# A change to a kernel

A Trainium2 kernel in raw Bass. Each change is traced through the code before it is run; then its result is given, and at the end why.

## The inputs

The reference program's inputs, by name, type and shape:

~~~text
L0_attn_x: float32 [8, 2048, 512]
L0_attn_log_A: float32 [512, 64]
L0_attn_B_param: float32 [512, 64]
L0_attn_C: float32 [512, 64]
L0_attn_D: float32 [512]
L0_ffn_ln_g: float32 [512]
L0_ffn_ln_b: float32 [512]
L0_ffn_w_qkv_l: float32 [512, 1536]
L0_ffn_w_out_l: float32 [512, 512]
L0_ffn_null_q: float32 [512]
L0_ffn_rt_q: float32 [1, 512]
L0_ffn_rt_kv: float32 [1, 512]
L0_ffn_rms_g: float32 [512]
L0_ffn_w_q_h: float32 [512, 512]
L0_ffn_w_kv_h: float32 [512, 8, 128]
L0_ffn_null_kv: float32 [2, 8, 64]
L0_ffn_w_out_h: float32 [512, 512]
~~~

## The kernel

This version passes the check below. Parts that the changes do not touch are left out, as marked.

~~~python
from contextlib import ExitStack
import numpy as np
import concourse.bass as bass
import concourse.mybir as mybir
F32 = mybir.dt.float32
I32 = mybir.dt.int32
U32 = mybir.dt.uint32
BF16 = mybir.dt.bfloat16
F32R = mybir.dt.float32r
ALU = mybir.AluOpType
ACT = mybir.ActivationFunctionType
AX_X = mybir.AxisListType.X
AX_XY = mybir.AxisListType.XY
P = 128
BATCH, SEQ, DIM, STATE = 8, 2048, 512, 64
HEADS, DH = 8, 64
HDH = HEADS * DH
QKV = 3 * HDH
WIN = 64
PAIRS = HEADS // 2
CHUNK = P
NCH = SEQ // CHUNK
TILES = BATCH * NCH
KC = DIM // P
# ... lines 25 to 27 left out
NQ, NKV = 512, 1024
# ... lines 29 to 35 left out
def open_tensors(nc, ctx, dtype=F32):
    def sb(name, shape, dt=dtype):
        return ctx.enter_context(nc.sbuf_tensor(name, shape, dt))
    def ps(name, shape, dt=dtype):
        return ctx.enter_context(nc.psum_tensor(name, shape, dt))
    def sem(name):
        return ctx.enter_context(nc.semaphore(name))
# ... lines 43 to 59 left out
def prepare_phase(nc, x, log_A, B_param, C, D, keep, kpad, first_group, cb_wide, new_sem, spent):
# ... lines 61 to 63 left out
    with ExitStack() as ctx:
        sb, ps, _ = open_tensors(nc, ctx)
# ... lines 66 to 72 left out
        raw = sb("raw", [P, 3, 2, P])
# ... lines 74 to 101 left out
        with nc.Block() as block:
            @block.sync
            def _(sp):
                for n, a in enumerate((log_A, B_param, C)):
                    rows = a.rearrange("(h p two) n -> p h (two n)", p=P, two=2)
# ... lines 107 to 119 left out
            def _(pool):
# ... lines 121 to 129 left out
            def _(pe):
# ... lines 131 to 146 left out
            def _(act):
# ... lines 148 to 165 left out
            def _(v):
# ... lines 167 to 210 left out
    step(nc.vector.scalar_tensor_tensor(out=mean[:, :], in0=sums[:, :, 1], scalar=float(rest), in1=sums[:, :, 0],
                                        op0=ALU.mult, op1=ALU.add))
# ... lines 213 to 216 left out
    step(nc.vector.scalar_tensor_tensor(out=tmp[:, :], in0=sums[:, :, 1], scalar=float(rest), in1=sums[:, :, 0],
                                        op0=ALU.mult, op1=ALU.add))
    step(nc.vector.tensor_reduce(tmp2[:, :], bn[:, :, :, 2::3], AX_XY, ALU.add))
    step(nc.vector.scalar_tensor_tensor(out=tmp[:, :], in0=tmp[:, :], scalar=P / 2, in1=tmp2[:, :],
                                        op0=ALU.mult, op1=ALU.add))
# ... lines 222 to 228 left out
def conv_homes(sb):
    cols = NCH * BATCH
# ... lines 231 to 244 left out
def conv_phase(nc, x, keep, kpad, x2, homes, xg, first_in, x2_out, load_weights, new_sem, spent):
# ... lines 246 to 248 left out
    with ExitStack() as ctx:
        sb, ps, _ = open_tensors(nc, ctx)
# ... lines 251 to 275 left out
        with nc.Block() as block:
            @block.sync
            def _(sp):
# ... lines 279 to 301 left out
            def _(v):
                HALF = SUB // 2
                def normalise(g, sub, it, par, h):
                    src = xg[g % 2][:, :, :, columns(sub * SUB + h * HALF, HALF)].rearrange("p c b d -> p b c d")
                    dst = xn[par][:, h * HALF:(h + 1) * HALF, :]
                    nc.vector.tensor_tensor(dst.rearrange("p d (b c) -> p b c d", c=NCH), src, spread(mean[:, :], [NCH, BATCH], [1, NCH], [0, HALF]),
                                            ALU.subtract).then_inc(norm_step, 1)
                    v.wait_ge(norm_step, it * 2 + h + 1)
                    nc.vector.tensor_tensor(dst, dst, by_column(rstd), ALU.mult).then_inc(normed, 1)
# ... lines 311 to 375 left out
            def _(act):
# ... lines 377 to 381 left out
                def keep_tails(it):
                    wait(act, states_summed, it * 2)
                    for h in range(2):
                        act.wait_ge(tails_turned, it * 2 + h + 1)
                        nc.scalar.activation(tail[:, 4 * h:4 * h + 4, :], ps_tail[:, 4 * h:4 * h + 4, :],
                                             ACT.Identity).then_inc(tails_made, 1)
# ... lines 388 to 392 left out
                def turn_toep(it):
                    act.wait_ge(toep_in, it * 16 + 16)
                    nc.scalar.activation(toep[it % 2][:, :, :], toep_back[:, :, ::-1], ACT.Identity).then_inc(toep_made, 1)
# ... lines 396 to 413 left out
            def _(pool):
# ... lines 415 to 429 left out
            def _(pe):
# ... lines 431 to 451 left out
                def make_y(it, par):
                    pe.wait_ge(toep_made, it + 1)
                    pe.wait_ge(scanned, it + 1)
                    for h in range(2):
# ... lines 456 to 462 left out
                        for i in range(4):
                            for f in pair:
                                q, mine = f % 2 * 4 + i, slice(f // 2 * STATE, (f // 2 + 1) * STATE)
# ... lines 466 to 481 left out
def light_weights_phase(nc, raws, raw_in, w, x2, last_group, x2_out, spent):
    with ExitStack() as ctx:
        sb, ps, sem = open_tensors(nc, ctx)
        g_col, b_col, null_row, raw_rt, raw, raw_o = raws
# ... lines 486 to 491 left out
        made, hi_made, dve = (sem(f"lw_{n}") for n in "made hi dve".split())
# ... lines 493 to 497 left out
        with nc.Block() as block:
            @block.gpsimd
            def _(pool):
# ... lines 501 to 503 left out
            def _(sp):
                for c in range(NCH):
                    store_chunk(sp, x2, last_group, x2_out, DIM // P - 1, c)
                for stored in x2_out:
                    sp.wait_ge(stored, 16 * NCH // 4 * (DIM // P))
            @block.tensor
            def _(pe):
# ... lines 511 to 522 left out
            def _(v):
                v.wait_ge(raw_in, RAWS_IN)
                nc.vector.tensor_scalar(g_q[:, :], g_col[:, :], DH ** -0.5, None, ALU.mult).then_inc(dve, 1)
# ... lines 526 to 540 left out
                nc.vector.tensor_tensor(w["out_lo"][:, :, :], raw_o[:, :, :], w["out_hi"][:, :, :].bitcast(F32),
                                        ALU.subtract).then_inc(dve, 1)
                nc.vector.tensor_reduce(rt_mean[:, :], raw_rt, AX_X, ALU.add).then_inc(dve, 1)
                v.wait_ge(dve, RT_SUM)
                nc.vector.tensor_scalar(rt_mean[:, :], rt_mean[:, :], 1.0 / DIM, None, ALU.mult).then_inc(dve, 1)
# ... lines 546 to 553 left out
            def _(act):
# ... lines 555 to 561 left out
                nc.scalar.activation(w["out_hi"][:, :, :], raw_o[:, :, :], ACT.Identity).then_inc(hi_made, 1)
ROUTES = 2
NULL_COLS = 72
ROWS = ROUTES * BATCH
QB, KVB = NQ // P, NKV // P
RING = 8
GT = 4
FIRST = 8
LOOK = 5
STAT_AT = ((0, 1), (2,), (3, 4), (5,))
SLOTS = 6
PER_SEQ = NCH // GT * SLOTS
BIG_BIT = 30
GROUP = GT * P
def product(nc, out, left, right, first=True, last=True):
    (lh, ll), (rh, rl) = left, right
    nc.tensor.matmul(out, lh, rh, start=first, stop=False)
    nc.tensor.matmul(out, lh, rl, start=False, stop=False)
    return nc.tensor.matmul(out, ll, rh, start=False, stop=last)
# ... lines 581 to 592 left out
def light_phase(nc, x2, out, w, keep, s_all, cut, ahead, tables):
# ... lines 594 to 596 left out
    with ExitStack() as ctx:
        sb, ps, sem = open_tensors(nc, ctx)
# ... lines 599 to 618 left out
        xt_hi = sb("l_xt_hi", [P, KC, RING * P], F32R)
        xt_lo = sb("l_xt_lo", [P, KC, RING * P], F32R)
# ... lines 621 to 634 left out
        ps_s = ps("l_ps_s", [P, 2, PAIRS, 2 * P])
# ... lines 636 to 665 left out
        SIDE, MAIN, BOTH = slice(0, WIN), slice(WIN, WIN + P), slice(0, WIN + P)
        def key_runs(j, win):
            at, end = j % RING * P, RING * P
# ... lines 669 to 706 left out
        def rounds(g, j, b):
            if not isinstance(g, int):
                first = j // 2 * 3 + j % 2 * 2
# ... lines 710 to 726 left out
        with nc.Block() as block:
            @block.sync
            def _(sp):
# ... lines 730 to 737 left out
                for slot in range(SLOTS):
                    sp.dma_start(ahead[:, slot, :], x2_t[FIRST + slot]).then_inc(ahead_in[slot], 16)
                sp.wait_ge(x_normed, 1)
                sp.dma_start(xin[:, 0, :], x2_t[2]).then_inc(x_in[0], 16)
                def body(g, j, live, b, routing=False):
# ... lines 743 to 757 left out
                    if not routing:
                        for slot, k in tiles_ahead(j, b):
# ... lines 760 to 762 left out
                            sp.dma_start(ahead[:, slot, :], x2_t[b * PER_SEQ + (FIRST + k + SLOTS)]).then_inc(ahead_in[slot], 16)
# ... lines 764 to 767 left out
            def _(pe):
# ... lines 769 to 776 left out
                def unit(bank, what, made):
                    kind, n, group = what
                    tokens = slice(group % 2 * GROUP, (group % 2 + 1) * GROUP)
                    for k in range(KC):
                        if kind == "v":
                            mine = slice(tokens.start + n * P, tokens.start + (n + 1) * P)
# ... lines 783 to 799 left out
                def scores(j):
                    t = (j - 7) % NCH
                    for pair in range(PAIRS):
                        for h, win in ((0, 0), (1, 1), (0, 1), (1, 0)):
                            rows = slice(h * DH, (h + 1) * DH)
# ... lines 805 to 818 left out
                def turn_side(j):
                    for n in range(HEADS):
                        side, cols = prob[j % 2][:, n // PAIRS, n % PAIRS, SIDE], slice(n * WIN, (n + 1) * WIN)
# ... lines 822 to 835 left out
                pe.wait_ge(zeroed, ZEROED)
# ... lines 837 to 875 left out
                    nc.tensor.matmul(ps_d[:, 0:COLS], tables["before"], tables["equal_c"], start=True, stop=True)
# ... lines 877 to 882 left out
                    nc.tensor.matmul(ps_d[:, 0:COLS], tables["before"], tables["chosen"], start=True, stop=True)
# ... lines 884 to 961 left out
            def _(act):
# ... lines 963 to 967 left out
                def keep_xt(g, j):
                    wait(act, xt_made, g + 1)
                    nc.scalar.activation(xt_hi[:, :, j % RING * P:(j % RING + 1) * P],
                                         ps_c[:, :].rearrange("p (k t) -> p k t", k=KC), ACT.Identity).then_inc(xt_hi_kept, 1)
# ... lines 972 to 974 left out
                def keep_unit(bank, what, kept):
                    if what[0] == "v":
                        nc.scalar.activation(unit_target(what), bank[:, :], ACT.Identity).then_inc(kept, 1)
# ... lines 978 to 980 left out
                act.wait_ge(zeroed, ZEROED)
# ... lines 982 to 1009 left out
                def body(g, j, live, b, routing=False):
# ... lines 1011 to 1029 left out
                    if live(9):
                        wait(act, o_made, g - 8)
                        nc.scalar.activation(at_hi[:, :, :].rearrange("p k t -> p (k t)"), ps_d[:, :],
                                             ACT.Identity).then_inc(o_hi_kept, 1)
                    if live(7):
                        exps(g, (j - 7) % NCH, 0)
                    if live(8):
                        wait(act, main1_made, g - 7)
                        nc.scalar.activation(pt_main[:, 1, :, :].rearrange("p a q -> p (a q)"), ps_a[:, :],
                                             ACT.Identity).then_inc(main1_kept, 1)
# ... lines 1040 to 1049 left out
            def _(v):
                nc.vector.memset(wall[:, :], -1e30).then_inc(zeroed, 1)
                nc.vector.memset(dots[:, :, :].rearrange("p r n -> p (r n)"), 0.0).then_inc(zeroed, 1)
                nc.vector.memset(pt_side[:, :, :, :].rearrange("p h a q -> p (h a q)"), 0.0).then_inc(zeroed, 1)
                nc.vector.memset(val_side[:, :, :].rearrange("p r n -> p (r n)"), 0.0).then_inc(zeroed, 1)
                v.wait_ge(zeroed, ZEROED)
                def keep_xt_lo(g, j):
                    mine = slice(j % RING * P, (j % RING + 1) * P)
                    wait(v, xt_hi_kept, g + 1)
                    nc.vector.tensor_tensor(xt_lo[:, :, mine], ps_c[:, :].rearrange("p (k t) -> p k t", k=KC),
                                            xt_hi[:, :, mine].bitcast(F32), ALU.subtract).then_inc(xt_kept, 1)
                def keep_unit(bank, what, kept):
                    if what[0] == "v":
                        nc.vector.tensor_copy(unit_target(what), bank[:, :]).then_inc(kept, 1)
# ... lines 1064 to 1074 left out
                def squares(first, n, halves, at):
                    step, mean = stat_chain(at), keep["mean2"][:, columns(first, n)]
                    dev, var, square = dev_var[:, 0, 0:n], dev_var[:, 1, 0:n], square_all[:, :, 0:n]
                    wait(v, bn_made, first + n)
# ... lines 1079 to 1117 left out
                def look_ahead(j, b, which):
                    for slot, k in tiles_ahead(j, b)[which:which + 1]:
                        wait(v, ahead_in[slot], b * (16 * NCH // GT) + 16 * (j // GT + 2))
                        nc.vector.bn_stats(bn[:, j // GT % 2, slot, :], ahead[:, slot, :]).then_inc(bn_made, 1)
                        routing_dots(ahead[:, slot, :], dots_before(j, b, k), [dots[:, r, k:k + 1] for r in range(ROUTES)])
                        if k == PER_SEQ - 1:
                            first = b * PER_SEQ + FIRST
# ... lines 1125 to 1131 left out
                def step(ins, at=None):
# ... lines 1133 to 1135 left out
                    v.wait_ge(r_step, r_steps if at is None else at + r_steps)
# ... lines 1137 to 1167 left out
                def between():
                    groups = LOOK * NCH // GT
                    first = TILES - SLOTS
# ... lines 1171 to 1306 left out
                def body(g, j, live, b, routing=False):
# ... lines 1308 to 1335 left out
                    if live(9):
                        wait(v, o_hi_kept, g - 8)
                        nc.vector.tensor_tensor(at_lo[:, :, :].rearrange("p k t -> p (k t)"), ps_d[:, :],
                                                at_hi[:, :, :].bitcast(F32).rearrange("p k t -> p (k t)"),
                                                ALU.subtract).then_inc(o_kept, 1)
# ... lines 1341 to 1370 left out
            def _(pool):
# ... lines 1372 to 1379 left out
                pool.wait_ge(zeroed, ZEROED)
                def body(g, j, live, b, routing=False):
# ... lines 1382 to 1389 left out
                    if live(7):
                        t = (j - 7) % NCH
                        wait(pool, inv_made, g - 6)
                        for h in range(2):
                            mine = prob[t % 2][:, h, :, :]
# ... lines 1395 to 1407 left out
                steps(pool, body, make_tables)
def heavy_weights(nc, ctx, rms_g, w_q, w_kv, null_kv, w_out, null_q, w):
    sb, _, sem = open_tensors(nc, ctx)
# ... lines 1411 to 1417 stand in the diff
        sem(f"hw_{n}") for n in ("loaded", "null_in", "zeroed", "g_q", "hi", "lo", "null_hi"))
    LOADS, NULLS = 3, 5
# ... lines 1420 to 1430 stand in the diff
        sp.dma_start(raw_q[:, :, :], w_q.rearrange("(k p) n -> p k n", p=P)).then_inc(loaded, 16)
        sp.dma_start(raw_kv[:, :, :, :, :].rearrange("p k h w d -> p k (h w d)"),
                     w_kv.rearrange("(k p) h n -> p k (h n)", p=P)).then_inc(loaded, 16)
        sp.dma_start(w["out"][:, :, :], w_out.rearrange("(k p) n -> p k n", p=P)).then_inc(null_in, 16)
        for half in range(2):
            sp.dma_start(raw_null[half * DH:(half + 1) * DH, :], null_kv[0].rearrange("h d -> d h"),
                         allow_slow_non_contiguous=True).then_inc(null_in, 16)
        for row, src in ((w["null_v"][:, :], null_kv[1]), (w["null_row"][:, :], null_q)):
# ... lines 1439 to 1451 stand in the diff
            nc.scalar.activation(g_q[:, :], g_col[:, :], ACT.Identity, scale=DH ** -0.5).then_inc(g_q_made, 1)
            act.wait_ge(g_q_made, 1)
        for hi, _, raw, scale in parts(k):
            last = nc.scalar.activation(hi, raw, ACT.Identity, scale=scale[:, k:k + 1])
# ... lines 1456 to 1464 stand in the diff
            last = nc.vector.scalar_tensor_tensor(out=lo, in0=raw, scalar=scale[:, k:k + 1], in1=hi.bitcast(F32),
                                                  op0=ALU.mult, op1=ALU.subtract)
        return last
    return on_sync, on_gpsimd, on_scalar, nulls_on_scalar, on_vector
def routing_phase(nc, tables, keep, lists, weights):
    HI = max(QB, KVB)
    with ExitStack() as ctx:
        sb, ps, sem = open_tensors(nc, ctx)
# ... lines 1473 to 1487 left out
        with nc.Block() as block:
            @block.sync
            def _(sp):
                load_weights(sp)
            @block.gpsimd
            def _(pool):
# ... lines 1494 to 1497 left out
            def _(pe):
# ... lines 1499 to 1508 left out
            def _(act):
                nc.scalar.activation(column_b[:, :], column, ACT.Identity).then_inc(wide_made, 1)
                nc.scalar.activation(steps_wide[:, :, :], spread(steps[:, 0:P], [1, P], [0, NCH]), ACT.Identity).then_inc(wide_made, 1)
                for row in range(ROWS):
# ... lines 1513 to 1515 left out
                    nc.scalar.activation(listed[:, row, :, :].rearrange("p w h -> p (w h)"),
                                         ps_list[row % 4][:, 0:PARTS * HI], ACT.Identity).then_inc(list_kept, 1)
                round_nulls(act)
            @block.vector
            def _(v):
# ... lines 1521 to 1547 left out
                for n, name in enumerate(("factor", "mean", "scale")):
# ... lines 1549 to 1554 left out
def heavy_phase(nc, x2, out, w, keep, lists, shared, val):
    out_rows = out.rearrange("b n d -> (b n) d")
    x2_rows = x2.rearrange("b n d -> (b n) d")
    GROUPS = 1 + NKV // (GT * P)
# ... lines 1559 to 1564 stand in the diff
    HALF = KT // 2
    with ExitStack() as ctx:
        sb, ps, sem = open_tensors(nc, ctx)
        rows_in = [sb(f"h_rows{i}", [P, DIM]) for i in range(SLOTS)]
        at_prob = nc.sbuf_base
        prob = [sb(f"h_prob{i}", [P, NKV]) for i in range(2)]
        at_probs_t = nc.sbuf_base
        probs_t = [sb(f"h_probs_t{i}", [P, KT, P]) for i in range(4)]
# ... lines 1573 to 1589 stand in the diff
        res = [sb("h_res", [P, DIM]), shared]
        ps_s = [ps(f"h_ps_s{i}", [P, 2, 512]) for i in range(2)]
        ps_t = [ps(f"h_ps_t{i}", [P, KT // 2, P]) for i in range(2)]
        ps_o = ps("h_ps_o", [P, KC * P])
        ps_x = ps("h_ps_x", [P, 512])
        gathered = [sem(f"h_gathered{i}") for i in range(SLOTS)]
        res_out = [sem(f"h_res_out{i}") for i in range(2)]
        doubled = [sem(f"h_doubled{a}") for a in range(PAIRS)]
        (normed, xt_turned, xt_hi_kept, xt_kept, projected, hi_kept, lo_kept, v_kept, null_made,
         null_rows_kept, null_rows_turned, null_kept, s_made, max_step, max_made, exp_made, pt_made, pt_kept_dve, pt_kept_act, attended, gap_made,
         null_exp_made, null_part_made, null_turned, null_t_kept, inv_step, inv_wide_made, inv_turned, o_read, att_kept, out_made, res_made) = (
             sem("h_" + n) for n in (
                 "normed xt_turned xt_hi_kept xt_kept projected hi_kept lo_kept v_kept null_made "
                 "null_rows_kept null_rows_turned null_kept s_made max_step max_made exp_made pt_made pt_kept_dve pt_kept_act attended gap_made "
# ... lines 1604 to 1610 left out
        def entry(name, b, n):
            at = b * KVB + n if n < QB else (b + BATCH) * KVB + n - QB
            flat = lists[name][:, :, :].rearrange("p r h -> p (r h)")
            return flat[:, columns(at, 1)]
        def bank(m):
            return ps_s[m % 4 // 2][:, m % 2, :]
        def rows_bank(n):
            at = bank(n) if n < GT else (ps_t[0], ps_t[1], ps_o, ps_x)[n % GT]
            return at if n < GT else at[:, :] if n % GT >= 2 else at[:, :, :].rearrange("p a k -> p (a k)")
        with nc.Block() as block:
            @block.sync
            def _(sp):
                with sp.Fori(0, BATCH) as b:
                    for a in range(PAIRS):
# ... lines 1625 to 1633 stand in the diff
                    out=out_rows, out_offset=bass.IndirectOffsetOnAxis(ap=entry("token", t // QB, t % QB), axis=0),
                    in_=res[t % 2][:, :], in_offset=None, compute_op=ALU.add).then_inc(res_out[t % 2], 16)
            @block.gpsimd
            def _(pool):
                def gather(n):
                    if n >= SLOTS:
                        pool.wait_ge(xt_turned, n - SLOTS + 1)
                    b, t = n // ROWT, n % ROWT
# ... lines 1642 to 1646 left out
                for b in range(BATCH):
                    for n in range(b * ROWT + SLOTS, min((b + 1) * ROWT + SLOTS, BATCH * ROWT)):
                        gather(n)
                    for qt in range(QB):
# ... lines 1651 to 1658 left out
                        nc.gpsimd.tensor_copy(inv_wide[:, :].rearrange("p (h d) -> p h d", h=HEADS),
                                              spread(inv[:, qt % 2, :], [1, HEADS], [0, DH])).then_inc(inv_wide_made, 1)
# ... lines 1661 to 1666 left out
            def _(pe):
                def turn_rows(b, n):
                    pe.wait_ge(normed, b * ROWT + n + 1)
# ... lines 1670 to 1675 left out
                    if n >= 2 * GT:
                        pe.wait_ge(xt_kept, b * ROWT + n - GT + 1)
                    if n == 2 * GT + 3:
                        pe.wait_ge(null_kept, b + 1)
                    for k in range(KC):
                        last = nc.tensor.transpose(rows_bank(n)[:, k * P:(k + 1) * P],
# ... lines 1682 to 1690 stand in the diff
                    for k in range(KC):
                        cols = slice(t * P, (t + 1) * P)
                        last = product(nc, bank(t), (xt_hi[g % 2][:, k, cols], xt_lo[g % 2][:, k, cols]),
# ... lines 1694 to 1705 stand in the diff
                    for qt in range(QB):
                        last = nc.tensor.transpose(ps_x[:, qt * HEADS:(qt + 1) * HEADS], null_rows[:, qt * P:(qt + 1) * P],
                                                   ident[0:HEADS, 0:HEADS])
                    last.then_inc(null_rows_turned, 1)
                def scores(b, i):
                    qt, h = i // HEADS, i % HEADS
                    if i < 2:
# ... lines 1713 to 1723 stand in the diff
                    for half in range(2):
                        if i >= 1:
                            pe.wait_ge((pt_kept_dve, pt_kept_act)[half], b * STEPS + i)
                        for n in range(KT // 2):
                            at = (half * (KT // 2) + n) * P
                            last = nc.tensor.transpose(ps_t[half][:, n, :], prob[i % 2][:, at:at + P], ident[:, :])
                        last.then_inc(pt_made, 1)
                def attend(b, pair, half):
                    qt, k = pair // PAIRS, pair % PAIRS
                    pe.wait_ge((pt_kept_dve, pt_kept_act)[half], b * STEPS + 2 * pair + 2)
                    if k == 0 and half == 0:
                        wait(pe, o_read, b * QB + qt)
                    for n in range(half * HALF, (half + 1) * HALF):
                        for odd in range(2):
                            h = 2 * k + odd
# ... lines 1739 to 1761 left out
                def sequence(b, before, after):
                    pe.wait_ge(xt_kept, b * ROWT + GT)
                    for a in range(PAIRS):
# ... lines 1765 to 1769 left out
                        project_t(b, 0, a, w["q_hi"], w["q_lo"], a)
                    for g in range(1, GROUPS):
                        pe.wait_ge(xt_kept, b * ROWT + (g + 1) * GT)
                        for a in range(PAIRS):
                            if g == 1:
                                pe.wait_ge(lo_kept, b * ROWT + a + 1)
                            else:
                                pe.wait_ge(v_kept, b * KT + (g - 2) * GT + a + 1)
                            project_t(b, g, g * 8 - 4 + a, w["k_hi"], w["k_lo"], a)
                        if g == 1:
                            null_scores(b)
                        for t in range(GT):
                            if t == 2 and g + 1 < GROUPS:
                                for n in range((g + 1) * GT, (g + 2) * GT):
                                    turn_rows(b, n)
                            if t == 3 and g + 1 == GROUPS:
                                scores(b, 0)
                            pe.wait_ge(lo_kept, b * ROWT + g * GT + t + 1)
                            project_v(b, g, t)
                            if t == 0 and g == 1:
                                turn_null_rows(b)
                    scores(b, 1)
                    for i in range(STEPS + 2):
                        if i < STEPS:
                            turn_probs(b, i)
# ... lines 1795 to 1801 left out
                        if i >= 3 and i % 2 == 1:
                            for half in range(2):
                                attend(b, (i - 2) // 2, half)
# ... lines 1805 to 1813 left out
            def _(act):
                def keep_rows(b, n):
                    act.wait_ge(xt_turned, b * ROWT + n + 1)
# ... lines 1817 to 1819 left out
                        act.wait_ge(projected, b * 20 + 4)
                    nc.scalar.activation(xt_hi[n // GT % 2][:, :, n % GT * P:(n % GT + 1) * P],
                                         rows_bank(n).rearrange("p (k t) -> p k t", k=KC), ACT.Identity).then_inc(xt_hi_kept, 1)
                def keep_null(b, qt):
# ... lines 1824 to 1835 stand in the diff
                    if i >= 2:
                        act.wait_ge(pt_made, 2 * (b * STEPS + i) - 2)
                    nc.scalar.activation(prob[i % 2][:, :].rearrange("p (a k) -> p a k", a=2), ps_s[i % 2][:, :, :], ACT.Exp,
                                         bias=neg_max[:, qt % 2, h:h + 1],
                                         accum_out=total[:, qt % 2, h:h + 1]).then_inc(exp_made, 1)
                nc.scalar.preload_act_table_set("natural_log_exp_and_others")
                def sequence(b, before, after):
                    for a in range(PAIRS):
# ... lines 1844 to 1853 stand in the diff
                                    keep_rows(b, n)
                            if t == 3 and g + 1 == GROUPS:
                                exponential(b, 0)
                            act.wait_ge(projected, b * 20 + g * 8 + t + 1)
                            nc.scalar.activation(val[:, (g - 1) * GT + t, :], bank(t), ACT.Identity,
                                                 scale=entry("factor", b, g * GT + t)).then_inc(v_kept, 1)
                    for i in range(STEPS):
# ... lines 1861 to 1865 left out
                        nc.scalar.activation(probs_t[i % 4][:, HALF:, :], ps_t[1][:, :, :],
                                             ACT.Identity).then_inc(pt_kept_act, 1)
# ... lines 1868 to 1881 left out
            def _(v):
                def normalise(b, n):
                    slot = n % SLOTS
                    v.wait_ge(gathered[slot], (b * (ROWT // SLOTS) + n // SLOTS + 1) * 16)
                    nc.vector.tensor_scalar(rows_in[slot][:, :], rows_in[slot][:, :], entry("mean", b, n), entry("scale", b, n),
                                            ALU.subtract, ALU.mult).then_inc(normed, 1)
                def keep_rows_lo(b, n):
                    v.wait_ge(xt_hi_kept, b * ROWT + n + 1)
                    at = slice(n % GT * P, (n % GT + 1) * P)
                    nc.vector.tensor_tensor(xt_lo[n // GT % 2][:, :, at], rows_bank(n).rearrange("p (k t) -> p k t", k=KC),
# ... lines 1892 to 1908 stand in the diff
                    v.wait_ge(s_made, b * STEPS + i + 1)
                    nc.vector.tensor_reduce(at, ps_s[i % 2][:, :, :].rearrange("p a k -> p (a k)"), AX_X, ALU.max,
                                            negate=True).then_inc(max_step, 1)
                    v.wait_ge(max_step, b * STEPS + i + 1)
                    nc.vector.tensor_tensor(at, at, neg_null[:, qt, h:h + 1], ALU.min).then_inc(max_made, 1)
                def keep_result(b, qt):
                    v.wait_ge(out_made, b * QB + qt + 1)
                    wait(v, res_out[qt % 2], (b * (QB // 2) + qt // 2) * 16)
                    nc.vector.scalar_tensor_tensor(out=res[qt % 2][:, :], in0=ps_x[:, :], scalar=entry("factor", b, qt),
                                                   in1=w["null_row"][:, :], op0=ALU.mult, op1=ALU.subtract).then_inc(res_made, 1)
# ... lines 1919 to 1922 left out
                def divide(b, qt):
# ... lines 1924 to 1926 left out
                    nc.vector.tensor_tensor(att_t[:, :], ps_x[:, :], att_sum[:, :], ALU.mult).then_inc(att_kept, 1)
                def sequence(b, before, after):
# ... lines 1929 to 1932 left out
                    for a in range(PAIRS):
# ... lines 1934 to 1939 left out
                    for g in range(1, GROUPS):
                        for a in range(PAIRS):
                            keep_lo(b, g * 8 - 4 + a, g * GT + a)
                            if g + 1 < GROUPS:
# ... lines 1944 to 1950 stand in the diff
                            v.wait_ge(null_kept, b + 1)
                        if g + 1 < GROUPS:
                            for n in range((g + 1) * GT, (g + 2) * GT):
# ... lines 1954 to 1956 left out
                    for i in range(STEPS + 2):
# ... lines 1958 to 1972 left out
                        if i % HEADS == HEADS - 3 and i < STEPS:
                            v.wait_ge(max_made, b * STEPS + i + 3)
                            nc.vector.tensor_tensor(null_gap[:, qt % 2, :], neg_max[:, qt % 2, :], neg_null[:, qt, :],
                                                    ALU.subtract).then_inc(gap_made, 1)
# ... lines 1977 to 1994 left out
def ssm_then_routed_attention(nc, x, log_A, B_param, C, D, ln_g, ln_b, w_qkv, w_out, null_q, rt_q, rt_kv,
# ... lines 1996 to 1998 left out
    with ExitStack() as whole:
        sb, _, sem = open_tensors(nc, whole)
# ... lines 2001 to 2003 left out
        with ExitStack() as convolution:
            sb, _, new_sem = open_tensors(nc, convolution)
# ... lines 2006 to 2013 left out
            flat = first_group[:, :, :, :].rearrange("p c b d -> p (c b d)")
            sizes = (KC, KC, DIM, 2 * DIM, KC * QKV, KC * DIM)
            starts = [GROUP_LEN - sum(sizes[n:]) for n in range(len(sizes))]
            g_col, b_col, null_row, raw_rt, raw, raw_o = (flat[:, at:at + size] for at, size in zip(starts, sizes))
            raw_rt = raw_rt.rearrange("p (r n) -> p r n", r=ROUTES)
            raw, raw_o = (a.rearrange("p (k n) -> p k n", k=KC) for a in (raw, raw_o))
            raws = (g_col, b_col, null_row, raw_rt, raw, raw_o)
            def load_weights(sp):
# ... lines 2022 to 2026 left out
                for row, src in ((null_row, null_q), (raw_rt[:, 0], rt_q[0]), (raw_rt[:, 1], rt_kv[0])):
                    sp.dma_start(row, bass.AP(tensor=src.tensor, offset=src.offset,
                                              ap=[[0, P], [1, DIM]])).then_inc(raw_in, 16)
# ... lines 2030 to 2032 left out
        sb, _, _ = open_tensors(nc, whole)
# ... lines 2034 to 2036 left out
        carry = sb("ahead_then_values", [P, SLOTS + ROUTES, DIM])
        ahead, rt = carry[:, 0:SLOTS, :], carry[:, SLOTS:SLOTS + ROUTES, :]
        shared = sb("scores_then_results", [P, DIM])
# ... lines 2040 to 2042 left out
        with ExitStack() as light:
            sb, _, _ = open_tensors(nc, light)
            keep |= {n: sb(n, [P, TILES]) for n in ("rstd2", "shift2", "rstd23", "shift23")}
            w = {"rt": rt, "row": sb("w_row", [P, DIM])}
            w |= {n: sb(f"w_{n}", [P, PAIRS]) for n in ("bias_q", "bias_k")}
            w |= {n: sb(f"w_{n}", [P, KC, QKV], F32R) for n in ("qkv_hi", "qkv_lo")}
            w |= {n: sb(f"w_{n}", [P, KC, DIM], F32R) for n in ("out_hi", "out_lo")}
# ... lines 2050 to 2057 stand in the diff
_INS = ["L0_attn_x", "L0_attn_log_A", "L0_attn_B_param", "L0_attn_C", "L0_attn_D", "L0_ffn_ln_g", "L0_ffn_ln_b",
        "L0_ffn_w_qkv_l", "L0_ffn_w_out_l", "L0_ffn_null_q", "L0_ffn_rt_q", "L0_ffn_rt_kv", "L0_ffn_rms_g",
        "L0_ffn_w_q_h", "L0_ffn_w_kv_h", "L0_ffn_null_kv", "L0_ffn_w_out_h"]
_OUT = (BATCH, SEQ, DIM)
# ... lines 2062 to 2075 left out
~~~

## The check

Each version is built for the chip and then run in the instruction-level simulator with its race detector on. The run must end, and the outputs must be finite and agree with the reference within bounds. A version can fail by a data race, a semaphore race, a deadlock, NaN or inf, wrong values, a read of memory that it has not written, or a refusal by the build. The simulator fills memory that was never written with NaN and refuses most reads of bytes that still belong to an earlier tile.

## Change 1, to the kernel above

~~~diff
--- before.py
+++ after.py
@@ -1411,7 +1411,6 @@
     raw_q = sb("hw_raw_q", [P, KC, HDH])
     raw_kv = sb("hw_raw_kv", [P, KC, HEADS, 2, DH])
     raw_null = sb("hw_raw_null", [P, HEADS])
-    null_hi = sb("hw_null_hi", [P, HEADS], F32R)
     g_col = sb("hw_g", [P, KC])
     g_q = sb("hw_g_q", [P, KC])
     loaded, null_in, zeroed, g_q_made, hi_made, lo_made, null_hi_made = (
@@ -1420,11 +1419,15 @@
     def parts(k):
         return ((w["q_hi"][:, k, :], w["q_lo"][:, k, :], raw_q[:, k, :], g_q),
                 (by_head(w["k_hi"], k), by_head(w["k_lo"], k), raw_kv[:, k, :, 0, :], g_col),
-                (by_head(w["v_hi"], k), by_head(w["v_lo"], k), raw_kv[:, k, :, 1, :], g_col))
+                (by_head(w["v_hi"], k), by_head(w["v_lo"], k), raw_kv[:, k, :, 1, :], g_col),
+                (w["k_hi"][:, k, HDH:], w["k_lo"][:, k, HDH:], raw_kv[:, k, 0, 0, :], g_col))
     def by_head(a, k):
-        return a[:, k, :].rearrange("p (h d) -> p h d", h=HEADS)
-    def null_column(first, end):
-        return w["null_k"][first:end, :, :].rearrange("p h c -> p (h c)")[:, 0:(HEADS - 1) * (NULL_COLS + 1) + 1:NULL_COLS + 1]
+        return a[:, k, 0:HDH].rearrange("p (h d) -> p h d", h=HEADS)
+    def null_columns(a, half):
+        mine = slice(half * DH, half * DH + DH)
+        flat = a[mine, :, :].rearrange("p h c -> p (h c)")
+        step = NULL_COLS + 2
+        return flat[:, half:half + (PAIRS - 1) * step + 1:step], raw_null[mine, half::2]
     def on_sync(sp):
         sp.dma_start(g_col[:, :], rms_g.rearrange("(k p) -> p k", p=P),
                      allow_slow_non_contiguous=True).then_inc(loaded, 16)
@@ -1439,13 +1442,16 @@
             sp.dma_start(row, bass.AP(tensor=src.tensor, offset=src.offset,
                                       ap=[[0, P], [1, DIM]])).then_inc(null_in, 16)
     def on_gpsimd(pool):
-        nc.gpsimd.memset(w["null_k"][:, :, :].rearrange("p h c -> p (h c)").bitcast(F32), 0.0).then_inc(zeroed, 1)
+        for n in ("null_hi", "null_lo"):
+            nc.gpsimd.memset(w[n][:, :, :].rearrange("p h c -> p (h c)").bitcast(F32), 0.0).then_inc(zeroed, 1)
         pool.wait_ge(null_in, 16 * NULLS)
         pool.wait_ge(null_hi_made, 2)
-        pool.wait_ge(zeroed, 1)
-        nc.gpsimd.tensor_tensor(null_column(DH, P), raw_null[DH:P, :], null_hi[DH:P, :].bitcast(F32),
-                                ALU.subtract).then_inc(lo_made, 1)
-        pool.wait_ge(lo_made, 1)
+        pool.wait_ge(zeroed, 2)
+        for half in range(2):
+            lo, raw = null_columns(w["null_lo"], half)
+            hi, _ = null_columns(w["null_hi"], half)
+            nc.gpsimd.tensor_tensor(lo, raw, hi.bitcast(F32), ALU.subtract).then_inc(lo_made, 1)
+        pool.wait_ge(lo_made, 2)
     def on_scalar(act, k):
         if k == 0:
             act.wait_ge(loaded, 16 * LOADS)
@@ -1456,9 +1462,10 @@
         last.then_inc(hi_made, 1)
     def nulls_on_scalar(act):
         act.wait_ge(null_in, 16 * NULLS)
-        act.wait_ge(zeroed, 1)
-        nc.scalar.activation(null_column(0, DH), raw_null[0:DH, :], ACT.Identity).then_inc(null_hi_made, 1)
-        nc.scalar.activation(null_hi[DH:P, :], raw_null[DH:P, :], ACT.Identity).then_inc(null_hi_made, 1)
+        act.wait_ge(zeroed, 2)
+        for half in range(2):
+            hi, raw = null_columns(w["null_hi"], half)
+            nc.scalar.activation(hi, raw, ACT.Identity).then_inc(null_hi_made, 1)
     def on_vector(v, k):
         v.wait_ge(hi_made, k + 1)
         for hi, lo, raw, scale in parts(k):
@@ -1559,6 +1566,7 @@
     ROWT = GT * GROUPS
     KVG = GROUPS - 1
     KT = NKV // P
+    KEYS = GT * P
     SLOTS = 4
     STEPS = QB * HEADS
     LAST = BATCH * QB - 1
@@ -1573,17 +1581,18 @@
         rows_shape = [P, KC, GT * P]
         xt_hi = [sb("h_xt_hi0", rows_shape, F32R), nc.alloc_sbuf_tensor_at("h_xt_hi1", rows_shape, F32R, offset=at_prob)]
         xt_lo = [sb("h_xt_lo0", rows_shape, F32R), nc.alloc_sbuf_tensor_at("h_xt_lo1", rows_shape, F32R, offset=at_probs_t)]
-        q2_hi = sb("h_q2_hi", [P, HEADS, NQ], F32R)
-        q2_lo = sb("h_q2_lo", [P, HEADS, NQ], F32R)
-        k2 = sb("h_k2", [P, HEADS, NKV], F32R)
+        q_hi = sb("h_q_hi", [P, PAIRS, 2, NQ], F32R)
+        q_lo = sb("h_q_lo", [P, PAIRS, 2, NQ], F32R)
+        k_hi = sb("h_k_hi", [P, PAIRS, 2, KEYS], F32R)
+        k_lo = sb("h_k_lo", [P, PAIRS, 2, KEYS], F32R)
         neg_null = sb("h_neg_null", [P, QB, HEADS])
-        null_rows = sb("h_null_rows", [HEADS, NQ])
         neg_max = sb("h_neg_max", [P, 2, HEADS])
         total = sb("h_total", [P, 2, HEADS])
         null_gap = sb("h_null_gap", [P, 2, HEADS])
         null_exp = sb("h_null_exp", [P, 2, HEADS])
         inv = sb("h_inv", [P, 2, HEADS])
         att = sb("h_att", [P, HEADS, DH])
+        null_rows = att[0:HEADS, :, :].rearrange("p h d -> p (h d)")
         inv_wide = sb("h_inv_wide", [P, HDH])
         att_sum = sb("h_att_sum", [P, KC * P])
         att_t = sb("h_att_t", [P, KC * P])
@@ -1625,9 +1634,9 @@
                         sp.wait_ge(lo_kept, b * ROWT + a + 1)
                         for odd in range(2):
                             mine, other = slice(odd * DH, odd * DH + DH), slice(DH - odd * DH, P - odd * DH)
-                            for q2 in (q2_hi, q2_lo):
-                                sp.dma_start(q2[other, 2 * a + odd, :].bitcast(F32),
-                                             q2[mine, 2 * a + odd, :].bitcast(F32)).then_inc(doubled[a], 16)
+                            for q in (q_hi, q_lo):
+                                sp.dma_start(q[other, a, 1, :].bitcast(F32),
+                                             q[mine, a, 0, :].bitcast(F32)).then_inc(doubled[a], 16)
             def scatter(pool, t):
                 pool.wait_ge(res_made, t + 1)
                 nc.gpsimd.indirect_dma_start(
@@ -1682,9 +1691,9 @@
                                                    rows_in[n % SLOTS][:, k * P:(k + 1) * P], ident[:, :])
                     last.then_inc(xt_turned, 1)
                 def project_t(b, g, m, hi, lo, a):
+                    at = a * P + (DH if g == 2 else 0)
                     for k in range(KC):
-                        cols = slice(a * P, (a + 1) * P)
-                        last = product(nc, bank(m), (hi[:, k, cols], lo[:, k, cols]), (xt_hi[g % 2][:, k, :], xt_lo[g % 2][:, k, :]),
+                        last = product(nc, bank(m), (hi[:, k, at:at + P], lo[:, k, at:at + P]), (xt_hi[g % 2][:, k, :], xt_lo[g % 2][:, k, :]),
                                        k == 0, k == KC - 1)
                     last.then_inc(projected, 1)
                 def project_v(b, g, t):
@@ -1694,12 +1703,9 @@
                                        (w["v_hi"][:, k, :], w["v_lo"][:, k, :]), k == 0, k == KC - 1)
                     last.then_inc(projected, 1)
                 def null_scores(b):
-                    for h in range(HEADS):
-                        if h % 2 == 0:
-                            pe.wait_ge(doubled[h // 2], (b + 1) * 64)
-                        for q2 in (q2_hi, q2_lo):
-                            last = nc.tensor.matmul(ps_x[0:NULL_COLS, :], w["null_k"][:, h, :], q2[:, h, :],
-                                                    start=(h == 0 and q2 is q2_hi), stop=(h == HEADS - 1 and q2 is q2_lo))
+                    for a in range(PAIRS):
+                        last = product(nc, ps_x[0:NULL_COLS, :], (w["null_hi"][:, a, :], w["null_lo"][:, a, :]),
+                                       (q_hi[:, a, 0, :], q_lo[:, a, 0, :]), a == 0, a == PAIRS - 1)
                     last.then_inc(null_made, 1)
                 def turn_null_rows(b):
                     pe.wait_ge(null_rows_kept, b + 1)
@@ -1713,11 +1719,15 @@
                         pe.wait_ge(v_kept, b * KT + KT - 2 + 2 * i)
                     if i >= 2:
                         pe.wait_ge(exp_made, b * STEPS + i - 1)
-                    for half in range(2):
-                        cols, rows = slice(half * 512, half * 512 + 512), slice(qt * P, (qt + 1) * P)
-                        nc.tensor.matmul(ps_s[i % 2][:, half, :], q2_hi[:, h, rows], k2[:, h, cols], start=True, stop=False)
-                        last = nc.tensor.matmul(ps_s[i % 2][:, half, :], q2_lo[:, h, rows], k2[:, h, cols],
-                                                start=False, stop=True)
+                    a, odd, queries = h // 2, h % 2, slice(qt * P, (qt + 1) * P)
+                    if qt == 0:
+                        pe.wait_ge(doubled[a], (b + 1) * 64)
+                    for n, (q, k) in enumerate(((q_hi, k_hi), (q_hi, k_lo), (q_lo, k_hi))):
+                        for half in range(2):
+                            rows = slice((odd ^ half) * DH, (odd ^ half) * DH + DH)
+                            slot = (h - half) // 2 % PAIRS
+                            last = nc.tensor.matmul(ps_s[i % 2][:, half, :], q[rows, a, half, queries], k[rows, slot, half, :],
+                                                    start=(n == 0), stop=(n == 2))
                     last.then_inc(s_made, 1)
                 def turn_probs(b, i):
                     pe.wait_ge(exp_made, b * STEPS + i + 1)
@@ -1824,12 +1834,9 @@
                     act.wait_ge(null_turned, b * QB + qt + 1)
                     wait(act, att_kept, b * QB + qt)
                     nc.scalar.activation(att_sum[:, :], ps_x[:, :], ACT.Identity).then_inc(null_t_kept, 1)
-                def keep_hi(b, m, dst, cols, n):
+                def keep_hi(b, m, dst):
                     act.wait_ge(projected, b * 20 + m + 1)
-                    for odd in range(2):
-                        mine = slice(odd * DH, odd * DH + DH)
-                        last = nc.scalar.activation(dst[mine, 2 * (m % 4) + odd, cols], bank(m)[mine, :], ACT.Identity)
-                    last.then_inc(hi_kept, 1)
+                    nc.scalar.activation(dst, bank(m), ACT.Identity).then_inc(hi_kept, 1)
                 def exponential(b, i):
                     qt, h = i // HEADS, i % HEADS
                     act.wait_ge(max_made, b * STEPS + i + 1)
@@ -1844,10 +1851,10 @@
                         if a == 3:
                             for n in range(GT, 2 * GT):
                                 keep_rows(b, n)
-                        keep_hi(b, a, q2_hi, slice(0, NQ), a)
+                        keep_hi(b, a, q_hi[:, a, 0, :])
                     for g in range(1, GROUPS):
                         for a in range(PAIRS):
-                            keep_hi(b, g * 8 - 4 + a, k2, slice((g - 1) * GT * P, g * GT * P), a)
+                            keep_hi(b, g * 8 - 4 + a, k_hi[:, a, g - 1, :])
                         for t in range(GT):
                             if t == 2 and g + 1 < GROUPS:
                                 for n in range((g + 1) * GT, (g + 2) * GT):
@@ -1892,17 +1899,9 @@
                                             xt_hi[n // GT % 2][:, :, at].bitcast(F32), ALU.subtract).then_inc(xt_kept, 1)
                 def keep_lo(b, m, n):
                     v.wait_ge(hi_kept, b * ROWT + n + 1)
-                    for odd in range(2):
-                        mine, other = slice(odd * DH, odd * DH + DH), slice(DH - odd * DH, P - odd * DH)
-                        h = 2 * (m % 4) + odd
-                        if n < GT:
-                            last = nc.vector.tensor_tensor(q2_lo[mine, h, :], bank(m)[mine, :],
-                                                           q2_hi[mine, h, :].bitcast(F32), ALU.subtract)
-                        else:
-                            cols = slice((n // GT - 1) * GT * P, n // GT * GT * P)
-                            last = nc.vector.tensor_tensor(k2[other, h, cols], bank(m)[mine, :],
-                                                           k2[mine, h, cols].bitcast(F32), ALU.subtract)
-                    last.then_inc(lo_kept, 1)
+                    g, a = n // GT, n % GT
+                    hi, lo = (q_hi[:, a, 0, :], q_lo[:, a, 0, :]) if g == 0 else (k_hi[:, a, g - 1, :], k_lo[:, a, g - 1, :])
+                    nc.vector.tensor_tensor(lo, bank(m), hi.bitcast(F32), ALU.subtract).then_inc(lo_kept, 1)
                 def maximum(b, i):
                     qt, h = i // HEADS, i % HEADS
                     at = neg_max[:, qt % 2, h:h + 1]
@@ -1944,7 +1943,7 @@
                                 normalise(b, (g + 1) * GT + a)
                         if g == 1:
                             v.wait_ge(null_made, b + 1)
-                            nc.vector.tensor_copy(null_rows[:, :], ps_x[0:HEADS, :]).then_inc(null_rows_kept, 1)
+                            nc.vector.tensor_copy(null_rows, ps_x[0:HEADS, :]).then_inc(null_rows_kept, 1)
                             v.wait_ge(null_rows_turned, b + 1)
                             nc.vector.tensor_scalar(neg_null[:, :, :].rearrange("p q h -> p (q h)"), ps_x[:, 0:STEPS], -1.0, None,
                                                     ALU.mult).then_inc(null_kept, 1)
@@ -2050,8 +2049,10 @@
             light_weights_phase(nc, raws, raw_in, w, x2, last_group, x2_out, spent)
             light_phase(nc, x2, out, w, keep, s_all, cut, ahead, place)
         sb, _, _ = open_tensors(nc, whole)
-        w = {n: sb(f"w_{n}", [P, KC, HDH], F32R) for n in ("q_hi", "q_lo", "k_hi", "k_lo", "v_hi", "v_lo")}
-        w |= {"out": sb("w_out_h", [P, KC, DIM]), "null_k": sb("w_null_k", [P, HEADS, NULL_COLS], F32R)}
+        w = {n: sb(f"w_{n}", [P, KC, HDH], F32R) for n in ("q_hi", "q_lo", "v_hi", "v_lo")}
+        w |= {n: sb(f"w_{n}", [P, KC, HDH + DH], F32R) for n in ("k_hi", "k_lo")}
+        w |= {"out": sb("w_out_h", [P, KC, DIM]), "null_hi": sb("w_null_hi", [P, PAIRS, NULL_COLS], F32R),
+              "null_lo": sb("w_null_lo", [P, PAIRS, NULL_COLS], F32R)}
         w |= {n: sb(f"w_{n}", [P, DIM]) for n in ("null_v", "null_row")}
         routing_phase(nc, place, keep, lists, (rms_g, w_q_h, w_kv_h, null_kv, w_out_h, null_q, w))
         heavy_phase(nc, x2, out, w, keep, lists, shared, carry)
~~~

### Trace

1. The diff, hunk by hunk.
- `heavy_weights`: `null_hi` scratch goes (32 bytes a partition); `parts(k)` gains a fourth entry that writes columns `HDH:` of `k_hi`/`k_lo`; `null_columns` replaces `null_column`.
- `on_gpsimd`, `nulls_on_scalar`: two memsets, `zeroed` to 2; two ACT writes into `null_hi`, two Pool subtractions into `null_lo`.
- `heavy_phase` buffers: `q2_*` and `k2` become `q_hi/q_lo [P,4,2,512]` and `k_hi/k_lo [P,4,2,512]`; `null_rows` becomes a view of `att`.
- SP: doubling DMAs go from slot 0 to slot 1 of each pair, on `doubled[a]`.
- `project_t`: 64-column shift of the weights for g = 2.
- `null_scores`: four full-height products; its `doubled` waits go.
- `scores`: 64-row matmuls, three terms, and a `doubled` wait for qt = 0.
- `keep_hi`/`keep_lo`: one whole-bank instruction each. The weight shapes follow.

2. Fourth part of the weights. `w["k_hi"][:, k, HDH:]` is [128, 64] and `raw_kv[:, k, 0, 0, :]` is [128, 64], head 0's keys. The `then_inc(hi_made, 1)` stays on the last activation of the four, and `v.wait_ge(hi_made, k + 1)` precedes the subtractions. ScalarE's queue is strict FIFO, so the last one covers the earlier three. All 576 columns get written.

3. Null columns. Flattened width is 4 * 72 = 288 and the step is 74. Half 0 gives columns 0, 74, 148, 222, which are pair a, column 2a. Half 1 gives 1, 75, 149, 223, which are pair a, column 2a + 1. `raw_null[mine, half::2]` is [64, 4], matching. Half 1 starts at partition 64 for both inputs and the output. The Pool operations have SBUF operands only. `act.wait_ge(zeroed, 2)` orders both memsets before the ACT writes, and `null_hi_made` 2 with `zeroed` 2 orders the Pool ones. The semaphore counts match the increments.

4. Space. Old q2 pair 16 + 16 KiB and k2 32 KiB; new 16 + 16 + 16 + 16. `null_rows` frees 2 KiB. Weights: k_hi and k_lo grow by 4 * 64 * 4 = 1024 bytes each, and the null pair is 2 * 4 * 72 * 4 = 2304, as `null_k` was. The heavy phase is about level; the routing phase gains about 2 KiB and its total cannot be formed from printed lines.

5. Does the shifted projection hold the right heads? For g = 2, pair a, `at = a * P + 64`: rows 0–63 are head 2a + 1, rows 64–127 are head 2a + 2, and a = 3 takes columns 448–575, heads 7 and 0. In `scores`, h = 0, half 1: rows 64–127, `slot = (0 - 1) // 2 % 4 = 3`, head 0. h = 3, half 1: rows 0–63, slot 1, head 3. h = 6, half 1: rows 64–127, slot 2, head 6. The query side: `q[other, a, 1]` from `q[mine, a, 0]` puts head 2a on rows 64–127 of slot 1 and head 2a + 1 on rows 0–63. The values agree.

6. Row tiles and banks. For i even, half 0 always uses rows 0–63 and half 1 rows 64–127; for i odd the reverse, into the other `ps_s`. Each of the four banks therefore sees one row tile from `scores`. The PSUM page of the Trainium skill warns of different row tiles writing one bank together; here two row tiles run together only in different banks. Each bank's first term has `start=(n == 0)`, so the interleaved groups do not clear each other.

7. `null_scores` without its `doubled` waits. It now reads slot 0 only. At g = 1 the PE has passed `pe.wait_ge(lo_kept, b * ROWT + a + 1)` for a = 0..3, hence `lo_kept` ≥ 12b + 4. That covers `q_lo`, and `q_hi` through `hi_kept`, on which the vector engine waited. This place closes.

8. `doubled`. Four DMAs of 16 per pair give 64 per batch, and `scores` asks for (b + 1) * 64 at qt = 0 for every head. Slot 1 is safe. The next batch's overwrite of slot 0 is behind these waits, since `projected` follows them on PE.

9. Key side of `scores`: which key tiles have landed at the first call? At g = 2 the PE loop reads: `if t == 3 and g + 1 == GROUPS: scores(b, 0)`, and only after it `pe.wait_ge(lo_kept, b * ROWT + g * GT + t + 1)`. For b = 0 the waits at t = 0, 1, 2 are for `lo_kept` ≥ 9, 10, 11. The wait for 12 comes after `scores(0, 0)`.
What writes what: `keep_lo(b, g * 8 - 4 + a, g * GT + a)` with g = 2, a = 3 is n = 11; it writes `k_lo[:, 3, 1, :]` and raises `lo_kept` to 12.
What `scores(0, 0)` reads: n = 1, half 1, is `k_lo[64:128, 3, 1, :]` by step 5. That is exactly the tile not yet waited for.
The old code read `k2[:, 0, cols]` for h = 0, written at a = 0, so 11 was ample. The wraparound of head 0 to slot 3 is new.

10. Can another wait supply the order? The body of `scores` shows `pe.wait_ge(v_kept, b * KT + KT - 2 + 2 * i)`, for b = 0, i = 0 a value of 6. That is ACT's copy of g = 2, t = 1. ACT did `keep_hi` for m = 15 before it in its own FIFO, so `k_hi` slot 3 is ordered. ACT's waits on that path are on `projected` alone, and the `project_v` calls for t = 0 and 1 carry only `lo_kept` ≥ 10. Nothing there follows the vector engine's last subtraction.
`doubled[0]` needs only `lo_kept` ≥ 12b + 1. `exp_made` is waited for from i = 2 on. `xt_kept` for g = 2 comes before the g = 2 projections, so before `keep_lo` of n = 11 has any data. No chain remains.
The write by VectorE and the read by TensorE are unordered. In practice the subtraction may land early, as t = 0 to 2 take PE time, yet nothing enforces it.

11. Other key tiles. h = 1 is read by `scores(b, 1)`, after the t = 3 wait for 12, so all later calls are ordered. Overwriting `k_lo` in the next batch follows `projected` from PE, which is later in PE order.

12. `null_rows` over `att[0:8]`. Within a batch, `null_rows_turned` is waited for by the vector engine before it goes on. Across batches the readers of the last `att` lie in lines left out (1739–1761, 1801), so this stays open and carries no weight.

13. Weighing. The shapes, heads and counts hold. The one fault that printed lines show is the read of `k_lo[64:128, 3, 1, :]` in `scores(b, 0)` with `lo_kept` only at 12b + 11. It occurs in every batch, first at b = 0, and does not depend on a particular schedule for the detector, as no semaphore path joins the two. If the timing were bad at b = 0 the bytes could be unwritten. The forecast is a data race on `k_lo`.

Verdict before the run: it fails with a data race (chance of passing: 7 in 100).

### Result

The version failed with a data race.

~~~text
RaceCondition: Single-core race (core 0)
READ(h_k_lo) without proper synchronization with prior op WRITE(h_k_lo) which is DVE instruction #3726, but this READ is only synchronized with DVE instructions through #3725.
Prior Instruction I-35557 : DVE TensorTensor wait:S[h_hi_kept]>=12 out=[dt.float32r@h_k_lo_set+3584:[[4096, 128], [1, 512]]] in=[dt.float32@h_ps_s1_set+512:[[1024, 128], [1, 512]], dt.float32@h_k_hi_set+3584:[[4096, 128], [1, 512]]] op=AluOpType.subtract  update:S[h_lo_kept]++1
Current Instruction I-23331 :  PE Matmult out=[dt.float32@h_ps_s0_set+512:[[1024, 128], [1, 512]]] in=[dt.float32r@h_k_lo_set+265728:[[4096, 64], [1, 512]], dt.float32r@h_q_hi_set+262656:[[4096, 64], [1, 128]]] start_tensor_calc=False stop_tensor_calc=False tile_size=(64, 128) tile_position=(64, 0) 
~~~

## Trying a fix

Step 9 found this, and step 10 closed the detours. DVE #3726 is I-35557, which raises `h_lo_kept` after `h_hi_kept` >= 12. PE I-23331 reads `h_k_lo` on 64 partitions ordered only through #3725. The wait for 12 must precede `scores(b, 0)`.

~~~diff
--- before.py
+++ after.py
@@ -1793,7 +1793,7 @@
                                 for n in range((g + 1) * GT, (g + 2) * GT):
                                     turn_rows(b, n)
+                            pe.wait_ge(lo_kept, b * ROWT + g * GT + t + 1)
                             if t == 3 and g + 1 == GROUPS:
                                 scores(b, 0)
-                            pe.wait_ge(lo_kept, b * ROWT + g * GT + t + 1)
                             project_v(b, g, t)
                             if t == 0 and g == 1:
~~~

At g = 2, t = 3 the wait for 12b + 12 now stands before `scores(b, 0)`, so all key tiles are ordered. No count changes. The four g = 2 key projections are already issued there, and the last `keep_lo` needs only them and `keep_hi`, so a deadlock is unlikely. The main risk is a second fault that this one hid, above all `null_rows` over `att`, whose neighbouring readers are in left-out lines. Chance of passing: 82 in 100.

The patched version passed the check.

The pass confirms that waiting for the last `lo_kept` before `scores(b, 0)` orders the read, and that nothing hidden behind it fails the check; the patched version was not run on a chip. The patch cures the fault. It gives up issuing the first score matmuls, such as those on `k_hi`, ahead of the last subtraction; the wait could also stand inside `scores`, before the `k_lo` term.

## Why change 1 failed

The rule comes from the Trainium skill's architecture page: engines run in parallel and are ordered only through semaphores, so a wait, or a chain of waits, has to cover the step that writes the bytes read. Before the change the waits stood in the same place, but head 0's second-half keys lay in `k2[:, 0, ...]`, written at a = 0 (`lo_kept` 9 for b = 0), below the 11 already waited for. On a chip too, the read could find stale or unfinished `k_lo`; how often was not measured.

The trace in hindsight. Steps 9 and 10 decided it, and they hold: the last key tile against the count waited for, then the search for another order. Step 12 rested on left-out lines and stayed open. The patched version keeps `null_rows` over `att` and passes, so those left-out lines suffice in the simulator. The routing-phase space that step 4 could not total is settled likewise, since the build accepted it. So are the 64-row matmuls of step 6, in the simulator only.

To carry over. When a change in data layout moves which tile holds a head, recompute for the earliest consumer call which producer step now writes its bytes, and check that the semaphore count waited for before that call reaches that step, or that another chain of waits orders it, as `v_kept` does for `k_hi` here, above all where an index wraps to the last slot.
